# Two group-normalised self-attention layers with residuals over sixteen images

A Trainium2 kernel in Tile, and a series of changes to it. Each change is traced through the code, then its result is given.

The kernel adds to `x`, in each of two layers, the four-head attention of its group-normalised value; the work is 32 units `(b, l)` of four blocks, a block being one head pair and half of the 1024 positions. In a block VectorE writes the position term into a PSUM tile (`seed`), TensorE multiplies keys by queries onto it with `start=False` (`scores`), ScalarE takes the exponent with a constant shift, and `attend` sums values times probabilities in `po`. `ps_s` has three two-bank slots and `ps_o` has one, which fills all eight PSUM banks. `add_up` sums the probabilities on VectorE, `sums_of_p` reduces them over partitions, the denominators pass through `den_all` and come back as reciprocals by way of DRAM, and `finish` applies them and adds the residual. Tile orders the instructions by the tiles they touch and by slots, and `general_path` runs only if a denominator lies out of range.

## The reference

~~~python
import numpy as np
import jax
import jax.numpy as jnp
def _softmax(x, axis=-1):
    return jax.nn.softmax(x, axis=axis)
def _gelu(x):
    return jax.nn.gelu(x, approximate=True)
def _silu(x):
    return jax.nn.silu(x)
def _sigmoid(x):
    return jax.nn.sigmoid(x)
def _layernorm(x, axis=-1, eps=1e-5):
    m = jnp.mean(x, axis=axis, keepdims=True)
    v = jnp.var(x, axis=axis, keepdims=True)
    return (x - m) / jnp.sqrt(v + eps)
def _scatter_add(tgt, idx, src, axis=0):
    return tgt.at[idx].add(src)
def _segment_sum(src, seg, n):
    return jax.ops.segment_sum(src, seg, n)
kernel_name = 'mk_conv_preact_d2_conv_nhwc32_4b165c'
def setup_inputs(seed: int = 0):
    np.random.seed(seed)
    _w = jnp.asarray
    def _rec_inputs():
        import jax
        import jax.numpy as jnp
        _gk = jax.random.key(seed)
        x = -0.0002928 + 1 * jax.random.normal(jax.random.fold_in(_gk, 1), (16, 256, 32, 32), jnp.float32)
        return x
    x = _rec_inputs()
    def _L0_conv_setup():
        import jax, jax.numpy as jnp
        import numpy as np
        B, C, W, H = (16, 256, 32, 32)
        HEADS = 4
        key = jax.random.key(seed)
        ks = jax.random.split(key, 9)
        d = C // HEADS
        return {'x': jax.random.normal(ks[0], (B, C, W, H), jnp.float32), 'Wq': jax.random.normal(ks[1], (C, C), jnp.float32) * 0.05, 'bq': jax.random.normal(ks[2], (C,), jnp.float32) * 0.05, 'Wk': jax.random.normal(ks[3], (C, C), jnp.float32) * 0.05, 'bk': jax.random.normal(ks[4], (C,), jnp.float32) * 0.05, 'Wv': jax.random.normal(ks[5], (C, C), jnp.float32) * 0.05, 'bv': jax.random.normal(ks[6], (C,), jnp.float32) * 0.05, 'rel_h': jax.random.normal(ks[7], (1, HEADS, d, 1, H), jnp.float32), 'rel_w': jax.random.normal(ks[8], (1, HEADS, d, W, 1), jnp.float32)}
    _L0_conv_all = _L0_conv_setup()
    _L0_conv_in = {k: v for k, v in _L0_conv_all.items() if k in ('Wq', 'bq', 'Wk', 'bk', 'Wv', 'bv', 'rel_h', 'rel_w', )}
    del _L0_conv_all
    def _L1_conv_setup():
        import jax, jax.numpy as jnp
        import numpy as np
        B, C, W, H = (16, 256, 32, 32)
        HEADS = 4
        key = jax.random.key(seed)
        ks = jax.random.split(key, 9)
        d = C // HEADS
        return {'x': jax.random.normal(ks[0], (B, C, W, H), jnp.float32), 'Wq': jax.random.normal(ks[1], (C, C), jnp.float32) * 0.05, 'bq': jax.random.normal(ks[2], (C,), jnp.float32) * 0.05, 'Wk': jax.random.normal(ks[3], (C, C), jnp.float32) * 0.05, 'bk': jax.random.normal(ks[4], (C,), jnp.float32) * 0.05, 'Wv': jax.random.normal(ks[5], (C, C), jnp.float32) * 0.05, 'bv': jax.random.normal(ks[6], (C,), jnp.float32) * 0.05, 'rel_h': jax.random.normal(ks[7], (1, HEADS, d, 1, H), jnp.float32), 'rel_w': jax.random.normal(ks[8], (1, HEADS, d, W, 1), jnp.float32)}
    _L1_conv_all = _L1_conv_setup()
    _L1_conv_in = {k: v for k, v in _L1_conv_all.items() if k in ('Wq', 'bq', 'Wk', 'bk', 'Wv', 'bv', 'rel_h', 'rel_w', )}
    del _L1_conv_all
    return {
        "x": x,
        "L0_conv_Wq": _L0_conv_in["Wq"],
        "L0_conv_bq": _L0_conv_in["bq"],
        "L0_conv_Wk": _L0_conv_in["Wk"],
        "L0_conv_bk": _L0_conv_in["bk"],
        "L0_conv_Wv": _L0_conv_in["Wv"],
        "L0_conv_bv": _L0_conv_in["bv"],
        "L0_conv_rel_h": _L0_conv_in["rel_h"],
        "L0_conv_rel_w": _L0_conv_in["rel_w"],
        "L1_conv_Wq": _L1_conv_in["Wq"],
        "L1_conv_bq": _L1_conv_in["bq"],
        "L1_conv_Wk": _L1_conv_in["Wk"],
        "L1_conv_bk": _L1_conv_in["bk"],
        "L1_conv_Wv": _L1_conv_in["Wv"],
        "L1_conv_bv": _L1_conv_in["bv"],
        "L1_conv_rel_h": _L1_conv_in["rel_h"],
        "L1_conv_rel_w": _L1_conv_in["rel_w"],
    }
def reference(x, L0_conv_Wq, L0_conv_bq, L0_conv_Wk, L0_conv_bk, L0_conv_Wv, L0_conv_bv, L0_conv_rel_h, L0_conv_rel_w, L1_conv_Wq, L1_conv_bq, L1_conv_Wk, L1_conv_bk, L1_conv_Wv, L1_conv_bv, L1_conv_rel_h, L1_conv_rel_w):
    import jax
    import jax.numpy as jnp
    def _L0_conv_ref(x, Wq, bq, Wk, bk, Wv, bv, rel_h, rel_w):
        import jax, jax.numpy as jnp
        import numpy as np
        B, C, W, H = (16, 256, 32, 32)
        HEADS = 4
        b, c, w, h = x.shape
        heads = rel_h.shape[1]
        d = c // heads
        n = w * h
        xf = x.reshape(b, c, n)
        def proj(Wt, bt):
            y = jnp.einsum('oc,bcn->bon', Wt, xf) + bt[None, :, None]
            return y.reshape(b, heads, d, n)
        q = proj(Wq, bq)
        k = proj(Wk, bk)
        v = proj(Wv, bv)
        sim = jnp.einsum('bhdi,bhdj->bhij', q, k)
        rel = (rel_h + rel_w).reshape(heads, d, n)
        qpos = jnp.einsum('hdi,bhdj->bhij', rel, q)
        attn = jax.nn.softmax(sim + qpos, axis=-1)
        out = jnp.einsum('bhdn,bhmn->bhdm', v, attn)
        return out.reshape(b, c, w, h)
    def _L1_conv_ref(x, Wq, bq, Wk, bk, Wv, bv, rel_h, rel_w):
        import jax, jax.numpy as jnp
        import numpy as np
        B, C, W, H = (16, 256, 32, 32)
        HEADS = 4
        b, c, w, h = x.shape
        heads = rel_h.shape[1]
        d = c // heads
        n = w * h
        xf = x.reshape(b, c, n)
        def proj(Wt, bt):
            y = jnp.einsum('oc,bcn->bon', Wt, xf) + bt[None, :, None]
            return y.reshape(b, heads, d, n)
        q = proj(Wq, bq)
        k = proj(Wk, bk)
        v = proj(Wv, bv)
        sim = jnp.einsum('bhdi,bhdj->bhij', q, k)
        rel = (rel_h + rel_w).reshape(heads, d, n)
        qpos = jnp.einsum('hdi,bhdj->bhij', rel, q)
        attn = jax.nn.softmax(sim + qpos, axis=-1)
        out = jnp.einsum('bhdn,bhmn->bhdm', v, attn)
        return out.reshape(b, c, w, h)
    def _gn(v, G=16, eps=1e-5):
        B_, H_, W_, C_ = v.shape
        g = v.reshape(B_, H_, W_, G, C_ // G)
        m = jnp.mean(g, axis=(1, 2, 4), keepdims=True)
        s = jnp.var(g, axis=(1, 2, 4), keepdims=True)
        return ((g - m) / jnp.sqrt(s + eps)).reshape(v.shape)
    def _ln_c(v, eps=1e-6):
        m = jnp.mean(v, axis=-1, keepdims=True)
        s = jnp.var(v, axis=-1, keepdims=True)
        return (v - m) / jnp.sqrt(s + eps)
    def _ln_t(v, eps=1e-5):
        m = jnp.mean(v, axis=-1, keepdims=True)
        s = jnp.var(v, axis=-1, keepdims=True)
        return (v - m) / jnp.sqrt(s + eps)
    def _to_tokens(v):
        B_, H_, W_, C_ = v.shape
        return v.reshape(B_, H_ * W_, C_)
    def _from_tokens(t, like):
        return t.reshape(like.shape)
    x = x + _L0_conv_ref(_gn(x), L0_conv_Wq, L0_conv_bq, L0_conv_Wk, L0_conv_bk, L0_conv_Wv, L0_conv_bv, L0_conv_rel_h, L0_conv_rel_w)
    x = x + _L1_conv_ref(_gn(x), L1_conv_Wq, L1_conv_bq, L1_conv_Wk, L1_conv_bk, L1_conv_Wv, L1_conv_bv, L1_conv_rel_h, L1_conv_rel_w)
    return x
~~~

## The kernel

This version passes the check below.

~~~python
from contextlib import ExitStack
from itertools import chain
import concourse.bass as bass
import concourse.tile as tile
from concourse import mybir
from concourse.masks import make_identity
from concourse._compat import with_exitstack
F32 = mybir.dt.float32
F32R = mybir.dt.float32r
I32 = mybir.dt.int32
AF = mybir.ActivationFunctionType
ALU = mybir.AluOpType
AX = mybir.AxisListType
P = 128
HALF = 512
G = 16
EPS = 1e-5
SHIFT = 36.0
DEN_LO = 1e-22
DEN_HI = 1e24
class Shape:
    def __init__(self, x, layers):
        self.B, self.C, self.W, self.H = x.shape
        self.N = self.W * self.H
        self.NL = len(layers)
        self.HEADS = layers[0]["rel_h"].shape[1]
        self.D = self.C // self.HEADS
        self.CC = self.C // P
        self.NT = self.N // P
        self.NH = self.N // HALF
        self.GT = self.H // G
        self.COUNT = self.C * self.W * self.GT
        assert (self.D, self.CC, self.NT, self.NH, self.NL) == (64, 2, 8, 2, 2)
def flat(ap):
    return ap.rearrange("p w h -> p (w h)")
def rows(t, h):
    return t.rearrange("p c (w h) -> p (c w) h", h=h)
@with_exitstack
def fast_path(ctx, tc, sh, x, out, W, den_all):
    nc = tc.nc
    B, C, H, N, CC, NT, NH, D, GT = (
        sh.B, sh.C, sh.H, sh.N, sh.CC, sh.NT, sh.NH, sh.D, sh.GT
    )
    NL = sh.NL
    Q = NT // 2
    XH = HALF // H
    xpool = ctx.enter_context(tc.tile_pool(name="xpool", bufs=5))
    gnpool = ctx.enter_context(tc.tile_pool(name="gnpool", bufs=2))
    small = ctx.enter_context(tc.tile_pool(name="small", bufs=2))
    kqpool = ctx.enter_context(tc.tile_pool(name="kqpool", bufs=2))
    vpool = ctx.enter_context(tc.tile_pool(name="vpool", bufs=2))
    ppool = ctx.enter_context(tc.tile_pool(name="ppool", bufs=12))
    apool = ctx.enter_context(tc.tile_pool(name="apool", bufs=3))
    fpool = ctx.enter_context(tc.tile_pool(name="fpool", bufs=2))
    opool = ctx.enter_context(tc.tile_pool(name="opool", bufs=2))
    dpool = ctx.enter_context(tc.tile_pool(name="dpool", bufs=2, space=bass.MemoryType.DRAM))
    ps_s = ctx.enter_context(tc.tile_pool(name="ps_s", bufs=3, space=bass.MemoryType.PSUM))
    ps_o = ctx.enter_context(tc.tile_pool(name="ps_o", bufs=1, space=bass.MemoryType.PSUM))
    xt = {}
    def load_x(b):
        xt[b] = xpool.tile([P, CC, N], F32, tag="x", name=f"x_{b}")
        for cc in range(CC):
            nc.sync.dma_start(xt[b][:, cc, :], flat(x[b, cc * P : (cc + 1) * P]))
    units = [(b, 0) for b in range(3)]
    for b in range(3, B):
        units += [(b - 3, 1), (b, 0)]
    units += [(b, 1) for b in range(B - 3, B)]
    NU = len(units)
    ks, qs, abt, vts, xns = {}, {}, {}, {}, {}
    def psum2(name):
        return ps_s.tile([P, 2, HALF], F32, tag="s", name=name)
    def psum_out(name):
        return ps_o.tile([P, 2, HALF], F32, tag="o", name=name)
    reds, negs, sums, rss = {}, {}, {}, {}
    def grouped(t, g):
        return t.rearrange("p c (w g t) -> p g (c w) t", g=G, t=GT)[:, g]
    def of_group(u, g, func, into, **bias):
        junk = small.tile([P, CC * sh.W, GT], F32, tag="junk", name=f"junk_{u}_{g}")
        nc.scalar.activation(
            junk, grouped(xt[units[u][0]], g), func, accum_out=into[:, g : g + 1], **bias
        )
    def norm_sums(u, gs):
        if u not in reds:
            reds[u] = small.tile([P, G], F32, tag="red", name=f"red_{u}")
        for g in gs:
            of_group(u, g, AF.Identity, reds[u])
    def zeroed(name):
        pm = psum2(name)[:, 0, :G]
        nc.vector.memset(pm, 0.0)
        return pm
    def mean_of_rows(pm, red):
        for h in range(2):
            nc.tensor.matmul(
                pm[h * D : (h + 1) * D, :], W.avg[:, :D], red,
                start=False, stop=True, skip_group_check=True,
            )
    def norm_mean(u, pm):
        mean_of_rows(pm, reds.pop(u))
        negs[u] = small.tile([P, G], F32, tag="neg", name=f"neg_{u}")
        nc.scalar.mul(negs[u], pm, -1.0)
        sums[u] = small.tile([P, G], F32, tag="sum", name=f"sum_{u}")
    def norm_squares(u, gs):
        for g in gs:
            of_group(u, g, AF.Square, sums[u], bias=negs[u][:, g : g + 1])
    def norm_var(u, pm):
        mean_of_rows(pm, sums.pop(u))
        var = small.tile([P, G], F32, tag="var", name=f"var_{u}")
        nc.scalar.activation(var, pm, AF.Identity, bias=W.eps)
        rstd = small.tile([P, G], F32, tag="rstd", name=f"rstd_{u}")
        nc.gpsimd.tensor_tensor(rstd, var, W.mhalf[:, :G], ALU.pow)
        shift = small.tile([P, G], F32, tag="nshift", name=f"nshift_{u}")
        nc.gpsimd.tensor_tensor(shift, negs.pop(u), rstd, ALU.mult)
        rss[u] = (rstd, shift)
        xns[u] = gnpool.tile([P, CC, N], F32, tag="gn", name=f"xn_{u}")
    def norm_apply(u, gs):
        rstd, shift = rss[u]
        for g in gs:
            nc.scalar.activation(
                grouped(xns[u], g),
                grouped(xt[units[u][0]], g),
                AF.Identity,
                bias=shift[:, g : g + 1],
                scale=rstd[:, g : g + 1],
            )
    def project(u, pr, which, banks=psum2):
        l = units[u][1]
        w, bias = (W.wk, W.bk) if which == "k" else (W.wq, W.bq)
        pk = banks(f"p{which}_{u}_{pr}")
        for nh in range(NH):
            for cc in range(CC):
                nc.tensor.matmul(
                    pk[:, nh, :],
                    w[l][:, cc, pr * P : (pr + 1) * P],
                    xns[u][:, cc, nh * HALF : (nh + 1) * HALF],
                    start=(cc == 0),
                    stop=(cc == CC - 1),
                )
        def out_of_psum():
            t = kqpool.tile([P, N], F32, tag=which, name=f"{which}_{u}_{pr}")
            nc.scalar.activation(
                t.rearrange("p (a n) -> p a n", a=NH), pk, AF.Identity, bias=bias[l][:, pr : pr + 1]
            )
            (ks if which == "k" else qs)[u, pr] = t
        return out_of_psum
    def positions(u, pr):
        l = units[u][1]
        pa = psum2(f"pa_{u}_{pr}").rearrange("p a (e r) -> p (a e) r", r=P)
        for j in range(NT):
            nc.tensor.matmul(
                pa[:, j, :],
                qs[u, pr][:, j * P : (j + 1) * P],
                W.rel[l][:, pr, :],
                start=(j % Q == 0),
                stop=(j % Q == Q - 1),
                skip_group_check=True,
            )
        def out_of_psum():
            abt[u, pr] = kqpool.tile([P, NT, P], F32, tag="abt", name=f"abt_{u}_{pr}")
            nc.scalar.copy(abt[u, pr], pa)
        return out_of_psum
    def values(u, g):
        l = units[u][1]
        if g == 0:
            vts[u] = vpool.tile([P, NT, C], F32, tag="v", name=f"v_{u}")
        pv = psum2(f"pv_{u}_{g}").rearrange("p a (b c) -> p (a b) c", c=C)
        for i in range(4):
            t = 4 * g + i
            for cc in range(CC):
                nc.tensor.matmul(
                    pv[:, i, :],
                    xns[u][:, cc, t * P : (t + 1) * P],
                    W.wv[l][:, cc, :],
                    start=(cc == 0 and i % 2 == 0),
                    stop=(cc == CC - 1 and i % 2 == 1),
                    skip_group_check=True,
                )
        def out_of_psum():
            nc.scalar.copy(vts[u][:, 4 * g : 4 * g + 4, :], pv)
        return out_of_psum
    seeds, probs, accs, outs = {}, {}, {}, {}
    def seed(blk, j):
        u, pr, half = blk
        ps = (psum_out if j in (Q - 1, Q) else psum2)(f"ps_{u}_{pr}_{half}_{j}")
        ab = abt[u, pr][:, j, :].rearrange("p (h r) -> p h r", h=2)
        nc.vector.tensor_tensor(
            ps.rearrange("p h (w y) -> p h w y", y=H),
            ab[:, :, :H].unsqueeze(2).to_broadcast([P, 2, XH, H]),
            ab[:, :, H + half * XH : H + (half + 1) * XH]
            .unsqueeze(3)
            .to_broadcast([P, 2, XH, H]),
            ALU.add,
        )
        seeds[blk, j] = ps
    def scores(blk, j):
        u, pr, half = blk
        ps = seeds.pop((blk, j))
        for h in range(2):
            hs = slice(h * D, (h + 1) * D)
            nc.tensor.matmul(
                ps[:, h, :],
                ks[u, pr][hs, j * P : (j + 1) * P],
                qs[u, pr][hs, half * HALF : (half + 1) * HALF],
                start=False,
                stop=True,
                skip_group_check=True,
            )
        p = ppool.tile([P, 2, HALF], F32, tag="p", name=f"p_{u}_{pr}_{half}_{j}")
        nc.scalar.activation(p, ps, AF.Exp, bias=W.shift)
        probs[blk, j] = p
    def add_up(blk, j):
        u, pr, half = blk
        if j == 0:
            return
        if j == 1:
            accs[blk] = apool.tile([P, 2, HALF], F32, tag="acc", name=f"acc_{u}_{pr}_{half}")
            nc.vector.tensor_tensor(accs[blk], probs[blk, 0], probs[blk, 1], ALU.add)
        else:
            nc.vector.tensor_tensor(accs[blk], accs[blk], probs[blk, j], ALU.add)
    def attend(blk, po, js):
        u, pr, half = blk
        for j in js:
            p = probs[blk, j]
            for h in range(2):
                c0 = pr * P + h * D
                nc.tensor.matmul(
                    po[h * D : (h + 1) * D, :],
                    vts[u][:, j, c0 : c0 + D],
                    p[:, h, :],
                    start=(j == 0),
                    stop=(j == NT - 1),
                )
    index, rdens, dens = {}, {}, {}
    def sums_of_p(two, pd):
        R = P // 4
        for x, blk in enumerate(two):
            acc = accs.pop(blk)
            for h in range(2):
                r0 = (2 * x + h) * R
                nc.tensor.matmul(
                    pd[r0 : r0 + R, :], W.ones[:, :R], acc[:, h, :],
                    start=True, stop=True, tile_position=(0, r0),
                )
    def take_out(blk, po):
        u, pr, half = blk
        if half == 0:
            outs[blk] = opool.tile([P, HALF], F32, tag="ou", name=f"ou_{u}_{pr}")
            nc.scalar.copy(outs[blk], po[:, 0, :])
            return
        both = opool.tile([P, 2, HALF], F32, tag="od", name=f"od_{u}_{pr}")
        nc.scalar.copy(both, po)
        outs[blk] = both[:, 0, :]
        R = P // 4
        n = index[blk]
        for x in range(2):
            for h in range(2):
                r0 = (2 * x + h) * R
                nc.sync.dma_start(
                    den_all[h * D : (h + 1) * D, n - 1 + x, :], both[r0 : r0 + 1, 1, :]
                )
    def reciprocals(two):
        u, pr, _ = two[0]
        n = index[two[0]]
        r8 = fpool.tile([P, 2, 8], F32, tag="r8", name=f"r8_{u}_{pr}")
        nc.vector.reciprocal(r8, den_all[:, n : n + 2, :])
        for x, blk in enumerate(two):
            rd = dpool.tile([2, HALF], F32, tag="rd", name=f"rd_{u}_{pr}_{x}")
            nc.sync.dma_start(rd.rearrange("h (a b) -> (h a) b", b=8), r8[:, x, :])
            rdens[blk] = opool.tile([P, HALF], F32, tag=f"rden{x}", name=f"rden_{u}_{pr}_{x}")
            for h in range(2):
                nc.sync.dma_start(
                    rdens[blk][h * D : (h + 1) * D, :], rd[h : h + 1, :].to_broadcast([D, HALF])
                )
    def finish(blk):
        u, pr, half = blk
        b, l = units[u]
        xs = xt[b][:, pr, half * HALF : (half + 1) * HALF]
        o = outs.pop(blk)
        nc.vector.tensor_tensor(o, o, rdens.pop(blk), ALU.mult)
        nc.vector.scalar_tensor_tensor(xs, o, W.bv[l][:, pr : pr + 1], xs, ALU.add, ALU.add)
        if l == NL - 1 and half == NH - 1:
            nc.sync.dma_start(flat(out[b, pr * P : (pr + 1) * P]), xt[b][:, pr, :])
    blocks = [(u, pr, half) for u in range(NU) for pr in range(CC) for half in range(NH)]
    for n, blk in enumerate(blocks):
        index[blk] = n
    BPU = CC * NH
    FIRST, SECOND = list(range(Q)), list(range(Q, NT))
    GROUPS = (range(G // 2), range(G // 2, G))
    def nothing():
        return None
    def prepare(u, b):
        if b == 0:
            return values(u, 1), project(u, 1, "q")
        if b == 1:
            return project(u, 1, "k"), positions(u, 1)
        if u + 1 == NU:
            return nothing, nothing
        if b == 2:
            return project(u + 1, 0, "q"), project(u + 1, 0, "k")
        return values(u + 1, 0), positions(u + 1, 0)
    def block(n):
        blk = blocks[n]
        u, b = divmod(n, BPU)
        half = blk[2]
        before = blocks[n - 2 : n] if half == 0 and n > 0 else None
        after = blocks[n + 1] if n + 1 < len(blocks) else None
        one, two = u + 1 < NU, u + 2 < NU
        seed(blk, Q - 1)
        if half == 1:
            add_up(blocks[n - 1], NT - 2)
            add_up(blocks[n - 1], NT - 1)
        for j in FIRST:
            scores(blk, j)
        if b == 2 and u + 3 < NU and units[u + 3][0] not in xt:
            load_x(units[u + 3][0])
        first, second = prepare(u, b)
        if b == 0 and one:
            norm_apply(u + 1, GROUPS[0])
        if b == 1 and two:
            norm_sums(u + 2, GROUPS[1])
        if b >= 2 and two:
            norm_squares(u + 2, GROUPS[b - 2])
        first()
        second()
        add_up(blk, 1)
        if before:
            reciprocals(before)
        seed(blk, Q + 1)
        seed(blk, Q)
        if before:
            add_up(blk, 2)
            add_up(blk, 3)
        seed(blk, Q + 2)
        seed(blk, Q + 3)
        if before:
            finish(before[0])
            finish(before[1])
        else:
            add_up(blk, 2)
            add_up(blk, 3)
        for j in SECOND:
            scores(blk, j)
        add_up(blk, 4)
        add_up(blk, 5)
        po = psum_out(f"po_{n}")
        attend(blk, po[:, 0, :], FIRST)
        if two and half == 1:
            pm = zeroed(f"pm_{n}")
            (norm_mean if b == 1 else norm_var)(u + 2, pm)
        attend(blk, po[:, 0, :], SECOND)
        if b == 0 and two:
            norm_sums(u + 2, GROUPS[0])
        if b == 1 and one:
            norm_apply(u + 1, GROUPS[1])
        if after:
            seed(after, 0)
        if half == 1:
            add_up(blk, 6)
            add_up(blk, 7)
        if after:
            seed(after, 1)
            seed(after, 2)
        if half == 1:
            sums_of_p(blocks[n - 1 : n + 1], po[:, 1, :])
        take_out(blk, po)
    for b in range(3):
        load_x(b)
    def by_group(t):
        return t.rearrange("p c (w g t) -> p (c w) g t", g=G, t=GT)
    def spread(t):
        return t.unsqueeze(1).unsqueeze(3).to_broadcast([P, CC * sh.W, G, GT])
    def reduced(src, name):
        red = small.tile([P, CC, G], F32, tag=name, name=name)
        for cc in range(CC):
            nc.vector.tensor_reduce(
                red[:, cc, :],
                src[:, cc, :].rearrange("p (w g t) -> p g w t", g=G, t=GT),
                AX.XY,
                ALU.add,
            )
        return red
    def mean_of(pm, red):
        for cc in range(CC):
            nc.tensor.matmul(pm, W.avg, red[:, cc, :], start=(cc == 0), stop=(cc == CC - 1))
    pm0, pm1 = psum2("pm_0"), psum_out("pm_1")
    nc.vector.memset(pm1[:, :, :G], 0.0)
    mean_of(pm0[:, 0, :G], reduced(xt[0], "first_red"))
    neg = small.tile([P, G], F32, tag="first_neg", name="first_neg")
    nc.scalar.mul(neg, pm0[:, 0, :G], -1.0)
    sq = gnpool.tile([P, CC, N], F32, tag="gn", name="first_sq")
    xns[0] = gnpool.tile([P, CC, N], F32, tag="gn", name="xn_0")
    nc.vector.tensor_tensor(by_group(xns[0]), by_group(xt[0]), spread(neg), ALU.add)
    nc.vector.tensor_tensor(sq, xns[0], xns[0], ALU.mult)
    norm_sums(1, range(G))
    norm_mean(1, pm1[:, 0, :G])
    mean_of(pm0[:, 1, :G], reduced(sq, "first_sums"))
    var = small.tile([P, G], F32, tag="first_var", name="first_var")
    nc.vector.tensor_scalar(var, pm0[:, 1, :G], EPS, None, ALU.add)
    rstd = small.tile([P, G], F32, tag="first_rstd", name="first_rstd")
    nc.gpsimd.tensor_tensor(rstd, var, W.mhalf[:, :G], ALU.pow)
    nc.vector.tensor_tensor(by_group(xns[0]), by_group(xns[0]), spread(rstd), ALU.mult)
    norm_squares(1, range(G))
    project(0, 0, "q")()
    positions(0, 0)()
    norm_var(1, pm1[:, 1, :G])
    project(0, 0, "k", psum_out)()
    values(0, 0)()
    for j in range(Q - 1):
        seed(blocks[0], j)
    for n in range(len(blocks)):
        block(n)
    reciprocals(blocks[-2:])
    finish(blocks[-2])
    finish(blocks[-1])
@with_exitstack
def general_path(ctx, tc, sh, x, layers, out, W):
    nc = tc.nc
    C, H, N, CC, NT, NH, D, GT, HEADS = (
        sh.C, sh.H, sh.N, sh.CC, sh.NT, sh.NH, sh.D, sh.GT, sh.HEADS
    )
    one = ctx.enter_context(tc.tile_pool(name="g_one", bufs=1))
    gn = ctx.enter_context(tc.tile_pool(name="g_gn", bufs=2))
    work = ctx.enter_context(tc.tile_pool(name="g_work", bufs=2))
    pp = ctx.enter_context(tc.tile_pool(name="g_p", bufs=5))
    ps2 = ctx.enter_context(tc.tile_pool(name="g_ps", bufs=2, space=bass.MemoryType.PSUM))
    ps1 = ctx.enter_context(tc.tile_pool(name="g_pt", bufs=2, space=bass.MemoryType.PSUM))
    pso = ctx.enter_context(tc.tile_pool(name="g_po", bufs=2, space=bass.MemoryType.PSUM))
    rel = []
    for l, lw in enumerate(layers):
        rel_l = one.tile([P, CC, N], F32, tag=f"rel{l}", name=f"g_rel{l}")
        for hd in range(HEADS):
            r0, pr = (hd % 2) * D, hd // 2
            rh = work.tile([P, H], F32, tag="rh", name=f"g_rh{l}{hd}")
            rw = work.tile([P, sh.W], F32, tag="rw", name=f"g_rw{l}{hd}")
            nc.sync.dma_start(rh[r0 : r0 + D], lw["rel_h"][0, hd].rearrange("d x y -> d (x y)"))
            nc.sync.dma_start(rw[r0 : r0 + D], lw["rel_w"][0, hd].rearrange("d x y -> d (x y)"))
            nc.vector.tensor_tensor(
                rel_l[r0 : r0 + D, pr, :].rearrange("p (w y) -> p w y", y=H),
                rh[r0 : r0 + D].unsqueeze(1).to_broadcast([D, sh.W, H]),
                rw[r0 : r0 + D].unsqueeze(2).to_broadcast([D, sh.W, H]),
                ALU.add,
            )
        rel.append(rel_l)
    def group_mean(src, name):
        red = work.tile([P, CC, G], F32, tag="red", name=f"g_red{name}")
        for cc in range(CC):
            nc.vector.tensor_reduce(
                red[:, cc, :],
                src[:, cc, :].rearrange("p (w g t) -> p g w t", g=G, t=GT),
                AX.XY,
                ALU.add,
            )
        pm = ps1.tile([P, HALF], F32, tag="t", name=f"g_pm{name}")
        for cc in range(CC):
            nc.tensor.matmul(
                pm[:, :G], W.avg, red[:, cc, :], start=(cc == 0), stop=(cc == CC - 1)
            )
        return pm[:, :G].unsqueeze(2).to_broadcast([P, G, GT])
    def per_column(t):
        return t.unsqueeze(1).to_broadcast([P, CC * sh.W, H])
    def layer(xb, l):
        pm = group_mean(xb, f"m{l}")
        mean = work.tile([P, H], F32, tag="mean", name=f"g_mean{l}")
        nc.vector.tensor_copy(mean.rearrange("p (g t) -> p g t", t=GT), pm)
        xc = gn.tile([P, CC, N], F32, tag="gn", name=f"g_xc{l}")
        nc.gpsimd.tensor_tensor(rows(xc, H), rows(xb, H), per_column(mean), ALU.subtract)
        sq = gn.tile([P, CC, N], F32, tag="gn", name=f"g_sq{l}")
        nc.gpsimd.tensor_tensor(sq, xc, xc, ALU.mult)
        pv = group_mean(sq, f"v{l}")
        var = work.tile([P, H], F32, tag="var", name=f"g_var{l}")
        nc.vector.tensor_scalar(
            var.rearrange("p (g t) -> p g t", t=GT), pv, EPS, None, ALU.add
        )
        rstd = work.tile([P, H], F32, tag="rstd", name=f"g_rstd{l}")
        nc.gpsimd.tensor_tensor(rstd, var, W.mhalf, ALU.pow)
        nc.gpsimd.tensor_tensor(rows(xc, H), rows(xc, H), per_column(rstd), ALU.mult)
        vt = one.tile([P, NT, C], F32, tag="v", name=f"g_v{l}")
        for t in range(NT):
            pt = ps1.tile([P, HALF], F32, tag="t", name=f"g_pv{l}{t}")
            for cc in range(CC):
                nc.tensor.matmul(
                    pt[:, :C],
                    xc[:, cc, t * P : (t + 1) * P],
                    W.wv[l][:, cc, :],
                    start=(cc == 0),
                    stop=(cc == CC - 1),
                )
            nc.scalar.copy(vt[:, t, :], pt[:, :C])
        kq = {}
        for pr in range(CC):
            for which, w, bias in (("k", W.wk, W.bk), ("q", W.wq, W.bq)):
                pk = ps2.tile([P, NH, HALF], F32, tag="s", name=f"g_p{which}{l}{pr}")
                for nh in range(NH):
                    for cc in range(CC):
                        nc.tensor.matmul(
                            pk[:, nh, :],
                            w[l][:, cc, pr * P : (pr + 1) * P],
                            xc[:, cc, nh * HALF : (nh + 1) * HALF],
                            start=(cc == 0),
                            stop=(cc == CC - 1),
                        )
                t = one.tile([P, N], F32, tag=f"{which}{pr}", name=f"g_{which}{l}{pr}")
                nc.scalar.activation(
                    t.rearrange("p (a n) -> p a n", a=NH),
                    pk,
                    AF.Identity,
                    bias=bias[l][:, pr : pr + 1],
                )
                kq[which, pr] = t
        for hd in range(HEADS):
            for half in range(NH):
                block(xb, l, hd, half, kq, vt)
    def block(xb, l, hd, half, kq, vt):
        r0, pr = (hd % 2) * D, hd // 2
        rs = slice(r0, r0 + D)
        name = f"{l}_{hd}_{half}"
        ps_ = []
        for s in range(HALF // P):
            i0 = half * HALF + s * P
            ps = ps2.tile([P, NH, HALF], F32, tag="s", name=f"g_ps{name}_{s}")
            for nh in range(NH):
                jc = slice(nh * HALF, (nh + 1) * HALF)
                nc.tensor.matmul(
                    ps[:, nh, :], kq["q", pr][rs, i0 : i0 + P], kq["k", pr][rs, jc],
                    start=True, stop=False,
                )
                nc.tensor.matmul(
                    ps[:, nh, :], rel[l][rs, pr, i0 : i0 + P], kq["q", pr][rs, jc],
                    start=False, stop=True,
                )
            nmax = work.tile([P, 1], F32, tag="nmax", name=f"g_nmax{name}_{s}")
            nc.vector.tensor_reduce(nmax, ps, AX.XY, ALU.max, negate=True)
            p = pp.tile([P, N], F32, tag="p", name=f"g_p{name}_{s}")
            den = work.tile([P, 1], F32, tag="den", name=f"g_den{name}_{s}")
            nc.scalar.activation(
                p.rearrange("p (a n) -> p a n", a=NH), ps, AF.Exp, bias=nmax, accum_out=den
            )
            rden = work.tile([P, 1], F32, tag="rden", name=f"g_rden{name}_{s}")
            nc.vector.reciprocal(rden, den)
            nc.vector.tensor_scalar(p, p, rden, None, ALU.mult)
            ps_.append(p)
        po = pso.tile([P, HALF], F32, tag="o", name=f"g_po{name}")
        for j in range(NT):
            pt = ps1.tile([P, HALF], F32, tag="t", name=f"g_pt{name}_{j}")
            for s, p in enumerate(ps_):
                nc.tensor.transpose(
                    pt[:, s * P : (s + 1) * P], p[:, j * P : (j + 1) * P], W.ident
                )
            at = work.tile([P, HALF], F32, tag="at", name=f"g_at{name}_{j}")
            nc.vector.tensor_copy(at, pt)
            nc.tensor.matmul(
                po,
                vt[:, j, pr * P : (pr + 1) * P],
                at,
                start=(j == 0),
                stop=(j == NT - 1),
            )
        xs = xb[rs, pr, half * HALF : (half + 1) * HALF]
        nc.vector.scalar_tensor_tensor(
            xs, po[rs, :], W.bv[l][rs, pr : pr + 1], xs, ALU.add, ALU.add
        )
    with tc.For_i(0, sh.B, 1) as b:
        xb = one.tile([P, CC, N], F32, tag="x", name="g_x")
        for cc in range(CC):
            nc.sync.dma_start(
                xb[:, cc, :],
                x[bass.ds(b, 1), cc * P : (cc + 1) * P].rearrange("o p w h -> p (o w h)"),
            )
        for l in range(sh.NL):
            layer(xb, l)
        for cc in range(CC):
            nc.sync.dma_start(
                out[bass.ds(b, 1), cc * P : (cc + 1) * P].rearrange("o p w h -> p (o w h)"),
                xb[:, cc, :],
            )
class Weights:
    pass
@with_exitstack
def load_weights(ctx, tc, sh, layers, const):
    nc = tc.nc
    C, N, CC, D, HEADS, H = sh.C, sh.N, sh.CC, sh.D, sh.HEADS, sh.H
    stage = ctx.enter_context(tc.tile_pool(name="w_stage", bufs=3))
    psum = ctx.enter_context(tc.tile_pool(name="w_psum", bufs=2, space=bass.MemoryType.PSUM))
    W = Weights()
    W.ident = const.tile([P, P], F32, tag="ident", name="ident")
    make_identity(nc, W.ident)
    W.avg = const.tile([P, P], F32, tag="avg", name="avg")
    nc.vector.memset(W.avg, 1.0 / sh.COUNT)
    W.ones = const.tile([P, P], F32, tag="ones", name="ones")
    nc.vector.memset(W.ones, 1.0)
    W.mhalf = const.tile([P, H], F32, tag="mhalf", name="mhalf")
    nc.vector.memset(W.mhalf, -0.5)
    W.shift = const.tile([P, 1], F32, tag="shift", name="shift")
    nc.vector.memset(W.shift, -SHIFT)
    W.eps = const.tile([P, 1], F32, tag="eps", name="eps")
    nc.vector.memset(W.eps, EPS)
    W.wk, W.wq, W.wv, W.bk, W.bq, W.bv, W.rel = [], [], [], [], [], [], []
    for li, lw in enumerate(layers):
        for name, into in (("Wq", W.wq), ("Wk", W.wk), ("Wv", W.wv)):
            wn = stage.tile([P, CC, C], F32, tag="wn", name=f"wn{li}{name}")
            nc.sync.dma_start(wn, lw[name].rearrange("(oc p) c -> p oc c", p=P))
            w = const.tile([P, CC, C], F32, tag=f"{name}{li}", name=f"{name}{li}")
            pw = psum.tile([P, CC, C], F32, tag="pw", name=f"pw{li}{name}")
            for cc in range(CC):
                for oc in range(CC):
                    nc.tensor.transpose(
                        pw[:, cc, oc * P : (oc + 1) * P],
                        wn[:, oc, cc * P : (cc + 1) * P],
                        W.ident,
                    )
            nc.vector.tensor_copy(w, pw)
            into.append(w)
        for name, into in (("bq", W.bq), ("bk", W.bk), ("bv", W.bv)):
            t = const.tile([P, CC], F32, tag=f"{name}{li}", name=f"{name}{li}")
            nc.sync.dma_start(t, lw[name].rearrange("(cc p) -> p cc", p=P))
            into.append(t)
        rel = const.tile([P, CC, P], F32, tag=f"rel{li}", name=f"rel{li}")
        nc.vector.memset(rel, 0.0)
        for hd in range(HEADS):
            r0, pr = (hd % 2) * D, hd // 2
            nc.sync.dma_start(
                rel[r0 : r0 + D, pr, r0 : r0 + H],
                lw["rel_h"][0, hd].rearrange("d x y -> d (x y)"),
            )
            nc.sync.dma_start(
                rel[r0 : r0 + D, pr, r0 + H : r0 + H + sh.W],
                lw["rel_w"][0, hd].rearrange("d x y -> d (x y)"),
            )
        W.rel.append(rel)
    return W
@with_exitstack
def kernel_body(
    ctx: ExitStack,
    tc: tile.TileContext,
    x: bass.AP,
    layers: list,
    out: bass.AP,
):
    nc = tc.nc
    sh = Shape(x, layers)
    const = ctx.enter_context(tc.tile_pool(name="const", bufs=1))
    nblk = sh.NL * sh.B * sh.CC * sh.NH
    den_all = const.tile([P, nblk, 8], F32, tag="den_all", name="den_all")
    W = load_weights(tc, sh, layers, const)
    with tc.manual_schedule():
        fast_path(tc, sh, x, out, W, den_all)
    with ExitStack() as s:
        pool = s.enter_context(tc.tile_pool(name="chk", bufs=1))
        psum = s.enter_context(
            tc.tile_pool(name="chk_ps", bufs=1, space=bass.MemoryType.PSUM)
        )
        flatden = den_all.rearrange("p n e -> p (n e)")
        low = pool.tile([P, nblk * 8], F32, tag="low", name="low")
        nc.vector.tensor_scalar(low, flatden, DEN_LO, None, ALU.is_ge)
        good = pool.tile([P, nblk * 8], F32, tag="good", name="good")
        nc.vector.scalar_tensor_tensor(good, flatden, DEN_HI, low, ALU.is_le, ALU.mult)
        cnt = pool.tile([P, 1], F32, tag="cnt", name="cnt")
        nc.vector.tensor_reduce(cnt, good, AX.X, ALU.min)
        pc = psum.tile([P, 1], F32, tag="pc", name="pc")
        nc.tensor.matmul(pc[0:1, :], cnt, W.ones[:, 0:1], start=True, stop=True)
        flag = const.tile([1, 1], I32, tag="flag", name="flag")
        nc.vector.tensor_copy(flag, pc[0:1, :])
    ok = nc.values_load(flag[0:1, 0:1], min_val=0, max_val=P)
    with tc.If(ok < P):
        general_path(tc, sh, x, layers, out, W)
_PARTS = ["Wq", "bq", "Wk", "bk", "Wv", "bv", "rel_h", "rel_w"]
def kernel(**inputs):
    import numpy as _np
    import concourse.bacc as _bacc
    import concourse.tile as _tile
    from concourse import mybir as _mybir
    from concourse.bass_utils import run_bass_kernel_spmd as _run
    nc = _bacc.Bacc("TRN2", target_bir_lowering=False, num_devices=1)
    arrays = {}
    def given(name):
        a = _np.ascontiguousarray(inputs[name])
        arrays[f"in_{name}_dram"] = a
        return nc.dram_tensor(
            f"in_{name}_dram", a.shape, _mybir.dt.from_np(a.dtype), kind="ExternalInput"
        ).ap()
    x = given("x")
    layers = [{p: given(f"L{i}_conv_{p}") for p in _PARTS} for i in range(2)]
    out = nc.dram_tensor("out_0_dram", x.shape, _mybir.dt.float32, kind="ExternalOutput").ap()
    with _tile.TileContext(nc) as tc:
        kernel_body(tc, x, layers, out)
    r = _run(nc, [arrays], core_ids=[0])
    return r.results[0]["out_0_dram"]
~~~

## The check

Each version is built for the chip and then run in the instruction-level simulator with its race detector on. The run must end, and the outputs must be finite and agree with the reference within bounds. A version can fail by a data race (a PSUM bank conflict among them), a semaphore race, a deadlock, NaN or inf, wrong values, a read of memory that it has not written, or a refusal by the build. The simulator fills memory that was never written with NaN and refuses most reads of bytes that still belong to an earlier tile. Tile gives a tile its slot at its first write; tiles of one tag take their slots in the order in which the code first writes them, while other ready work may be reordered; a deadlock over slots is found when the kernel is built.

## Change 1, to the kernel above

~~~diff
--- before.py
+++ after.py
@@ -52,7 +52,7 @@
     ppool = ctx.enter_context(tc.tile_pool(name="ppool", bufs=12))
     apool = ctx.enter_context(tc.tile_pool(name="apool", bufs=3))
     fpool = ctx.enter_context(tc.tile_pool(name="fpool", bufs=2))
-    opool = ctx.enter_context(tc.tile_pool(name="opool", bufs=2))
+    opool = ctx.enter_context(tc.tile_pool(name="opool", bufs=4))
     dpool = ctx.enter_context(tc.tile_pool(name="dpool", bufs=2, space=bass.MemoryType.DRAM))
     ps_s = ctx.enter_context(tc.tile_pool(name="ps_s", bufs=3, space=bass.MemoryType.PSUM))
     ps_o = ctx.enter_context(tc.tile_pool(name="ps_o", bufs=1, space=bass.MemoryType.PSUM))
@@ -84,15 +84,10 @@
             reds[u] = small.tile([P, G], F32, tag="red", name=f"red_{u}")
         for g in gs:
             of_group(u, g, AF.Identity, reds[u])
-    def zeroed(name):
-        pm = psum2(name)[:, 0, :G]
-        nc.vector.memset(pm, 0.0)
-        return pm
     def mean_of_rows(pm, red):
         for h in range(2):
             nc.tensor.matmul(
-                pm[h * D : (h + 1) * D, :], W.avg[:, :D], red,
-                start=False, stop=True, skip_group_check=True,
+                pm[h * D : (h + 1) * D, :], W.avg[:, :D], red, start=True, stop=True
             )
     def norm_mean(u, pm):
         mean_of_rows(pm, reds.pop(u))
@@ -230,6 +225,10 @@
                     stop=(j == NT - 1),
                 )
     index, rdens, dens = {}, {}, {}
+    def take_out(blk, po):
+        u, pr, half = blk
+        outs[blk] = opool.tile([P, HALF], F32, tag="ou", name=f"ou_{u}_{pr}_{half}")
+        nc.scalar.copy(outs[blk], po)
     def sums_of_p(two, pd):
         R = P // 4
         for x, blk in enumerate(two):
@@ -240,22 +239,16 @@
                     pd[r0 : r0 + R, :], W.ones[:, :R], acc[:, h, :],
                     start=True, stop=True, tile_position=(0, r0),
                 )
-    def take_out(blk, po):
-        u, pr, half = blk
-        if half == 0:
-            outs[blk] = opool.tile([P, HALF], F32, tag="ou", name=f"ou_{u}_{pr}")
-            nc.scalar.copy(outs[blk], po[:, 0, :])
-            return
-        both = opool.tile([P, 2, HALF], F32, tag="od", name=f"od_{u}_{pr}")
-        nc.scalar.copy(both, po)
-        outs[blk] = both[:, 0, :]
+    def take_sums_out(two, pd):
+        u, pr, _ = two[0]
         R = P // 4
-        n = index[blk]
-        for x in range(2):
+        den = fpool.tile([P, HALF], F32, tag="den", name=f"den_{u}_{pr}")
+        nc.scalar.copy(den, pd)
+        for x, blk in enumerate(two):
             for h in range(2):
                 r0 = (2 * x + h) * R
                 nc.sync.dma_start(
-                    den_all[h * D : (h + 1) * D, n - 1 + x, :], both[r0 : r0 + 1, 1, :]
+                    den_all[h * D : (h + 1) * D, index[blk], :], den[r0 : r0 + 1, :]
                 )
     def reciprocals(two):
         u, pr, _ = two[0]
@@ -265,7 +258,7 @@
         for x, blk in enumerate(two):
             rd = dpool.tile([2, HALF], F32, tag="rd", name=f"rd_{u}_{pr}_{x}")
             nc.sync.dma_start(rd.rearrange("h (a b) -> (h a) b", b=8), r8[:, x, :])
-            rdens[blk] = opool.tile([P, HALF], F32, tag=f"rden{x}", name=f"rden_{u}_{pr}_{x}")
+            rdens[blk] = opool.tile([P, HALF], F32, tag="rden", name=f"rden_{u}_{pr}_{x}")
             for h in range(2):
                 nc.sync.dma_start(
                     rdens[blk][h * D : (h + 1) * D, :], rd[h : h + 1, :].to_broadcast([D, HALF])
@@ -306,7 +299,6 @@
         one, two = u + 1 < NU, u + 2 < NU
         seed(blk, Q - 1)
         if half == 1:
-            add_up(blocks[n - 1], NT - 2)
             add_up(blocks[n - 1], NT - 1)
         for j in FIRST:
             scores(blk, j)
@@ -324,44 +316,44 @@
         add_up(blk, 1)
         if before:
             reciprocals(before)
+        seed(blk, Q)
         seed(blk, Q + 1)
-        seed(blk, Q)
+        add_up(blk, 2)
+        add_up(blk, 3)
+        seed(blk, Q + 2)
         if before:
-            add_up(blk, 2)
-            add_up(blk, 3)
-        seed(blk, Q + 2)
+            finish(before[0])
         seed(blk, Q + 3)
         if before:
-            finish(before[0])
             finish(before[1])
-        else:
-            add_up(blk, 2)
-            add_up(blk, 3)
         for j in SECOND:
             scores(blk, j)
-        add_up(blk, 4)
-        add_up(blk, 5)
         po = psum_out(f"po_{n}")
         attend(blk, po[:, 0, :], FIRST)
-        if two and half == 1:
-            pm = zeroed(f"pm_{n}")
-            (norm_mean if b == 1 else norm_var)(u + 2, pm)
+        if two and b == 1:
+            norm_mean(u + 2, po[:, 1, :G])
+        if two and b == 3:
+            norm_var(u + 2, po[:, 1, :G])
         attend(blk, po[:, 0, :], SECOND)
         if b == 0 and two:
             norm_sums(u + 2, GROUPS[0])
         if b == 1 and one:
             norm_apply(u + 1, GROUPS[1])
+        take_out(blk, po[:, 0, :])
+        add_up(blk, 4)
+        add_up(blk, 5)
         if after:
             seed(after, 0)
+        add_up(blk, 6)
+        if after:
+            seed(after, 1)
         if half == 1:
-            add_up(blk, 6)
             add_up(blk, 7)
         if after:
-            seed(after, 1)
             seed(after, 2)
         if half == 1:
             sums_of_p(blocks[n - 1 : n + 1], po[:, 1, :])
-        take_out(blk, po)
+            take_sums_out(blocks[n - 1 : n + 1], po[:, 1, :])
     for b in range(3):
         load_x(b)
     def by_group(t):
@@ -382,7 +374,6 @@
         for cc in range(CC):
             nc.tensor.matmul(pm, W.avg, red[:, cc, :], start=(cc == 0), stop=(cc == CC - 1))
     pm0, pm1 = psum2("pm_0"), psum_out("pm_1")
-    nc.vector.memset(pm1[:, :, :G], 0.0)
     mean_of(pm0[:, 0, :G], reduced(xt[0], "first_red"))
     neg = small.tile([P, G], F32, tag="first_neg", name="first_neg")
     nc.scalar.mul(neg, pm0[:, 0, :G], -1.0)
~~~

The change moves the group means into `po[:, 1, :]`, where the denominator sums already are, starts each mean with `start=True`, splits the copies out, reorders seeds and adds, and resizes `opool`. Two things are to be checked: whether the mean matmuls and `sums_of_p` leave the sum open in `po[:, 0, :]` intact, and whether each `acc` holds all eight `probs` tiles before `sums_of_p` reads it.

A `psum_out` tile is `[P, 2, HALF]` in F32, so each middle index is 512 × 4 bytes, one 2 KiB bank. `attend` sums in `po[:, 0, :]`; the means and `sums_of_p` write `po[:, 1, :]`. A start clears has_written bits only in the bank and the 32-partition quadrants it writes, and rows 0–63 and 64–127 share no quadrant, so the open sum and both halves of the mean survive. The means leave bits clear past column 15, but `b` is 1 or 3 there, so `half` is 1 and the same block's `sums_of_p` sets them on 4 × 32 rows by 512 columns before the next `seed` tile of `ps_o`. For `pm1`, `project(0, 0, "k", psum_out)()` does so.

In a `half == 0` block `add_up` takes 1 (tiles 0 and 1) and 2 to 6; the next block, after one `seed`, calls `add_up(blocks[n - 1], NT - 1)`, tile 7. A `half == 1` block takes 1 to 7 itself, the last ahead of `sums_of_p`. Each accumulator holds eight tiles, once each.

`opool` takes 2 × 4 × 2 = 16 KiB and `den` 4 KiB, the 20 KiB that the old four tags took.

Verdict: it passes the check.

Result: the version passed the check.

## Change 2, to the kernel above

~~~diff
--- before.py
+++ after.py
@@ -91,8 +91,7 @@
     def mean_of_rows(pm, red):
         for h in range(2):
             nc.tensor.matmul(
-                pm[h * D : (h + 1) * D, :], W.avg[:, :D], red,
-                start=False, stop=True, skip_group_check=True,
+                pm[h * D : (h + 1) * D, :], W.avg[:, :D], red, start=True, stop=True
             )
     def norm_mean(u, pm):
         mean_of_rows(pm, reds.pop(u))
@@ -230,6 +229,10 @@
                     stop=(j == NT - 1),
                 )
     index, rdens, dens = {}, {}, {}
+    def take_out(blk, po):
+        u, pr, half = blk
+        outs[blk] = opool.tile([P, HALF], F32, tag="ou", name=f"ou_{u}_{pr}_{half}")
+        nc.scalar.copy(outs[blk], po)
     def sums_of_p(two, pd):
         R = P // 4
         for x, blk in enumerate(two):
~~~

The change gives the matmuls in `mean_of_rows` `start=True`, drops their `skip_group_check`, and adds a second definition of `take_out` above the existing one. Two things are to be checked: whether the second matmul's start leaves the first matmul's rows of `pm` intact, and whether the `take_out` that `block` calls matches the `po` it is handed and writes `den_all`.

`mean_of_rows` writes rows 0–63 for `h = 0` and rows 64–127 for `h = 1`. These are different 32-partition quadrants, so the second start clears no bit of the first, and `pm` holds the right means. The later `def take_out(blk, po)` rebinds the name, so `block` calls the one that takes a two-bank `po` and fills `den_all`.

The rest of the bank decides. The Trainium skill's page "PSUM — Partial Sum Buffer" states that such a start clears the has_written bits of the whole 2 KiB bank, and that VectorE writes change no bits. In `block`, `zeroed` takes a `psum2` slot, and the means set bits again in only 16 of its first bank's 512 columns.

The next three `psum2` tiles are `seed(after, 0)`, `seed(after, 1)` and `seed(after, 2)`, all coded ahead of `scores(after, ...)`. They fill the three slots of `ps_s`, so one lands there. Its `h = 0` matmul has `start=False` and, finding clear bits in columns 16 to 511, overwrites the seed. The position term is lost for 128 keys, and the softmax comes out wrong.

Verdict: it gives wrong values.

Result: the version gave wrong values.

~~~text
output 0 (16, 256, 32, 32): relative error 2.203e-01 (under 2e-2 is asked for); farthest at (6, 11, 15, 2): 0.9390924572944641 for -6.254299163818359
~~~

## Change 3, on top of change 1

~~~diff
--- before.py
+++ after.py
@@ -52,7 +52,7 @@
     ppool = ctx.enter_context(tc.tile_pool(name="ppool", bufs=12))
     apool = ctx.enter_context(tc.tile_pool(name="apool", bufs=3))
     fpool = ctx.enter_context(tc.tile_pool(name="fpool", bufs=2))
-    opool = ctx.enter_context(tc.tile_pool(name="opool", bufs=4))
+    opool = ctx.enter_context(tc.tile_pool(name="opool", bufs=2))
     dpool = ctx.enter_context(tc.tile_pool(name="dpool", bufs=2, space=bass.MemoryType.DRAM))
     ps_s = ctx.enter_context(tc.tile_pool(name="ps_s", bufs=3, space=bass.MemoryType.PSUM))
     ps_o = ctx.enter_context(tc.tile_pool(name="ps_o", bufs=1, space=bass.MemoryType.PSUM))
~~~

The change lowers `bufs` of `opool` from 4 to 2, which applies to the tags `ou` and `rden`. Two things are to be checked: whether `finish` has released both `ou` tiles of a pair before `take_out` first writes the next pair's, and whether the two `rden` tiles that `reciprocals` fills can get slots without waiting on work queued behind them.

Take a pair of blocks n and n + 1 with n even. Each block's `take_out` writes one `ou` tile, which fills both slots. Their last readers are `finish(before[0])` and `finish(before[1])` in block n + 2, both ahead of `for j in SECOND:` and so ahead of that block's `take_out`. That ScalarE copy waits for the first `finish` on VectorE. The `finish` needs `rdens` from `reciprocals(before)`, which needs `den_all` as `take_sums_out` filled it in block n + 1; the seeds ahead of it on VectorE need PSUM slots that earlier exponents, `out_of_psum` copies and the copies in `take_out` and `take_sums_out` of block n + 1 free. All of this is coded ahead of the copy, so the slot comes free.

`reciprocals(before)` first writes two `rden` tiles in block n + 2, and the two `finish` calls of the same block pop and read them. The next `reciprocals` comes in block n + 4, or after the loop for blocks 126 and 127. For their slots its DMAs wait for those earlier `finish` calls, whose `rdens` were filled by DMAs queued on `nc.sync` ahead of the new ones. Two tiles are live in two slots, and no circle forms.

Verdict: it passes the check.

Result: the version passed the check.

## Change 4, on top of change 1

~~~diff
--- before.py
+++ after.py
@@ -44,7 +44,7 @@
     NL = sh.NL
     Q = NT // 2
     XH = HALF // H
-    xpool = ctx.enter_context(tc.tile_pool(name="xpool", bufs=5))
+    xpool = ctx.enter_context(tc.tile_pool(name="xpool", bufs=4))
     gnpool = ctx.enter_context(tc.tile_pool(name="gnpool", bufs=2))
     small = ctx.enter_context(tc.tile_pool(name="small", bufs=2))
     kqpool = ctx.enter_context(tc.tile_pool(name="kqpool", bufs=2))
@@ -374,6 +374,7 @@
         for cc in range(CC):
             nc.tensor.matmul(pm, W.avg, red[:, cc, :], start=(cc == 0), stop=(cc == CC - 1))
     pm0, pm1 = psum2("pm_0"), psum_out("pm_1")
+    nc.vector.memset(pm1[:, :, :G], 0.0)
     mean_of(pm0[:, 0, :G], reduced(xt[0], "first_red"))
     neg = small.tile([P, G], F32, tag="first_neg", name="first_neg")
     nc.scalar.mul(neg, pm0[:, 0, :G], -1.0)
~~~

The change lowers `bufs` of `xpool` from 5 to 4 and zeroes the first `G` columns of both banks of `pm1` before the first means. Two things are to be checked: whether each `load_x` in `block` can get a slot without waiting on work queued behind it, and whether the memset of `pm1` is ordered before the matmuls that `norm_mean` and `norm_var` issue.

`for b in range(3):` with `load_x(b)` fills three slots of `xpool`, and `load_x` in unit 1 fills the fourth, since `units[4]` is `(3, 0)`. Unit 3 is `(0, 1)`, batch 0 in its second layer. In its block with `b == 2`, block 14, `units[6]` is `(4, 0)`, so batch 4 is loaded. Batches 1, 2 and 3 still have units 5, 7 and 9 ahead, and `xt[0]` is still to be updated by `finish` for blocks 12 to 15, then stored.

Those `finish` calls are coded after the load. For blocks 12 and 13 they multiply by `rdens`, which `reciprocals(before)` fills through `nc.sync`, the queue of the load. By the Trainium skill's page "DMA: Bandwidth & Descriptors", a DMA's semaphore wait happens on the issuing sequencer. The load waits for the slot of `xt[0]`, the reciprocals' DMAs wait behind the load, `finish` waits for them, and the slot waits for `finish`.

The memset holds: Tile orders it ahead of the matmuls into `pm1`, whose `start=True` overwrites the zeros. The circle over the four `x` slots remains.

Verdict: it deadlocks.

Result: the version deadlocked.

~~~text
DeadlockException: Deadlock detected!
Tile x_4_2183 (needed by I-2184, InstDMACopy from kernel.py::63) is waiting for a slot of tag 'x' of pool 'xpool' (bufs=4); all of that tag's slots are held by x_0_205, x_1_208, x_2_211, x_3_1144.
If the tiles on a line above must be live at the same time, raise bufs= for their tag or give some of them another tag.
  line 675, in kernel: with _tile.TileContext(nc) as tc:
~~~
